# A change to a kernel

A Trainium2 kernel in raw Bass. Each change is traced through the code before it is run; then its result is given, and at the end why.

## The inputs

From the reference program:

~~~python
kernel_name = 'mk_decoder_postln_d2_seqx_r8_d26d7b'
~~~

The reference program's inputs, by name, type and shape:

~~~text
x: float32 [8, 256, 256]
ctx_2048: float32 [8, 64, 256]
L0_attn_in_proj_w: float32 [10272, 256]
L0_attn_conv_w: float32 [6144, 1, 4]
L0_attn_conv_b: float32 [6144]
L0_attn_dt_bias: float32 [32]
L0_attn_A_log: float32 [32]
L0_attn_D: float32 [32]
L0_attn_norm_w: float32 [4096]
L0_attn_out_proj_w: float32 [256, 4096]
L0_xattn_Wq: float32 [256, 256]
L0_xattn_bq: float32 [256]
L0_xattn_Wkv: float32 [256, 512]
L0_xattn_bkv: float32 [512]
L0_xattn_Wp: float32 [256, 256]
L0_xattn_bp: float32 [256]
L0_ffn_gate_w: float32 [704, 256]
L0_ffn_up_w: float32 [704, 256]
L0_ffn_down_w: float32 [256, 704]
L0_ffn_gate_s: float32 [704]
L0_ffn_up_s: float32 [704]
L0_ffn_down_s: float32 [256]
L1_attn_w_norm: float32 [256]
L1_attn_w_qkv: float32 [384, 256]
L1_attn_w_out: float32 [256, 256]
L1_xattn_Wq: float32 [256, 256]
L1_xattn_Wk: float32 [256, 256]
L1_xattn_Wv: float32 [256, 256]
L1_ffn_gate_w: float32 [64, 256]
L1_ffn_w_gate_up: float32 [64, 352, 256]
L1_ffn_w_down: float32 [64, 256, 176]
L1_ffn_ws_gate_up: float32 [704, 256]
L1_ffn_ws_down: float32 [256, 352]
~~~

## The kernel

This version passes the check below. Parts that the changes do not touch are left out, as marked.

~~~python
from contextlib import ExitStack
import numpy as np
import concourse.bass as bass
import concourse.mybir as mybir
F32 = mybir.dt.float32
BF16 = mybir.dt.bfloat16
ALU = mybir.AluOpType
ACT = mybir.ActivationFunctionType
AX = mybir.AxisListType
P = 128
E = 256
KE = E // P
B, S = 8, 256
T = B * S
NT = T // P
TPB = S // P
LN_EPS = 1e-5
LEAD = B + 1
H, HP, N, G, CK = 32, 128, 128, 8, 4
I = H * HP
HG = H // G
# ... lines 22 to 27 left out
class Resident:
    def __init__(self, nc, ctx):
        def sb(name, shape, dt):
            return ctx.enter_context(nc.sbuf_tensor(name, shape, dt))
# ... lines 32 to 35 left out
        self.ones = sb("ones", [P, P], F32)
# ... lines 37 to 44 left out
def clear(nc, sems):
    with nc.Block() as block:
        @block.gpsimd
        def _(pool):
            for one in sems:
                pool.sem_clear(one)
def forget(pool, r):
    for one in r.spent:
        pool.sem_clear(one)
    r.spent.clear()
def setup_stage(nc, a, r):
    with ExitStack() as ctx, ExitStack() as ctx2:
# ... lines 57 to 66 left out
        def _(pool):
            pool.memset(r.ident[:], 0.0)
            pool.memset(r.ones[:], 1.0)
# ... lines 70 to 85 left out
        def sb(name, shape, dt=F32):
            return ctx.enter_context(nc.sbuf_tensor(name, shape, dt))
        def sem(name):
            return ctx.enter_context(nc.semaphore(name))
# ... lines 90 to 96 left out
def mamba_dt(nc, a, r, cum_rows, dtc):
    with ExitStack() as ctx, ExitStack() as ctx2:
        ctx.callback(lambda: clear(nc, sems))
        def sb(name, shape, dt=F32):
            return ctx.enter_context(nc.sbuf_tensor(name, shape, dt))
        sems = []
        def sem(name):
            sems.append(ctx.enter_context(nc.semaphore(name)))
            return sems[-1]
# ... lines 106 to 111 left out
        ones = sb("dt_ones", [H, S])
# ... lines 113 to 153 left out
        def _(dve):
            dve.memset(ones[:], 1.0)
# ... lines 156 to 168 left out
            for b in range(B):
                sc = dve.tensor_tensor_scan(both[H:2 * H, b * S:(b + 1) * S], ones[:], raw[:, b * S:(b + 1) * S],
# ... lines 171 to 186 left out
        self.pg, self.q = divmod(at, B // 2)
# ... lines 188 to 204 left out
        def sb(name, shape, dt=F32):
            return ctx.enter_context(nc.sbuf_tensor(f"b{half}_{name}", shape, dt))
        sems = []
        def sem(name):
            sems.append(ctx.enter_context(nc.semaphore(f"b{half}_{name}")))
            return sems[-1]
# ... lines 211 to 288 left out
                    act.activation(pre[s.par][c][:], ps[s.par][c][:], ACT.Identity,
                                   bias=par[s.pg][:, c, CK:CK + 1], scale=par[s.pg][:, c, CK - 1:CK]).then_inc(tapped, 1)
            def silu(s):
                act.wait_ge(crossed, LEAD + s.n - 1)
                for c in range(BC):
                    act.wait_ge(convolved, LEAD + s.n * BC + c + 1)
                    act.activation(bc[s.par][c][:], pre[s.par][c][:], ACT.Silu).then_inc(silued, 1)
            def keep(s):
                act.wait_ge(crossed, LEAD + s.n + 1)
                for u in range(2):
                    ins = act.activation(rows(s, u), pcb[s.par][u][:, 0:TRI], ACT.Copy)
                ins.then_inc(kept, 1)
            def slot(s):
                if s[2]:
                    tap(s[2])
                if s[0]:
                    keep(s[0])
                if s[1]:
                    silu(s[1])
            pair_turns(act, slot, AHEAD)
        @block.vector
        def _(dve):
            dve.drain().then_inc(convolved, LEAD)
            def slot(s):
                s = s[0]
                loads(dve, s)
                for c in range(BC):
                    dve.wait_ge(tapped, LEAD + s.n * BC + c + 1)
                    conv_taps(dve, pre[s.par][c], ps[s.par][c], par[s.pg][:, c, :], 0, None).then_inc(convolved, 1)
            pair_turns(dve, slot, 0)
class Step:
    def __init__(self, g2, pg, two, vb):
        self.g2, self.pg, self.vb, self.two = g2, pg, vb, two
        self.g = g2 * 2 + pg
        self.p = two * 2 + vb
        self.n = self.g * NP + self.p
        self.opens = isinstance(two, int) and self.p == 0
def head_turns(eng, body, group=None):
    def groups(g2, last):
        for pg in range(2):
            if group:
                group(g2, pg)
            before = Step(g2, 0, NP // 2 - 1, 1) if pg else Step(g2 - 1, 1, NP // 2 - 1, 1)
            after = Step(g2, 1, 0, 0) if pg == 0 else (None if last else Step(g2 + 1, 0, 0, 0))
            body(before, Step(g2, pg, 0, 0), Step(g2, pg, 0, 1))
            with eng.Fori(0, NP // 2 - 1) as i:
                body(Step(g2, pg, i, 0), Step(g2, pg, i, 1), Step(g2, pg, i + 1, 0))
                body(Step(g2, pg, i, 1), Step(g2, pg, i + 1, 0), Step(g2, pg, i + 1, 1))
            body(Step(g2, pg, NP // 2 - 1, 0), Step(g2, pg, NP // 2 - 1, 1), after)
    with eng.Fori(0, GH // 2 - 1) as g2:
        groups(g2, False)
    groups(GH // 2 - 1, True)
def mamba_heads(nc, a, r, half, cum_rows, dtc, cb):
    with ExitStack() as ctx, ExitStack() as ctx2:
        ctx.callback(lambda: clear(nc, sems))
        def sb(name, shape, dt=F32):
            return ctx.enter_context(nc.sbuf_tensor(f"h{half}_{name}", shape, dt))
        def psum(name, shape):
            return ctx.enter_context(nc.psum_tensor(f"h{half}_{name}", shape, F32))
        sems = []
        def sem(name):
            sems.append(ctx.enter_context(nc.semaphore(f"h{half}_{name}")))
            return sems[-1]
        XG = 2
        TW = 2 * TPB
        w_in = [sb(f"w{i}", [P, KE, HG, XG, HP], F32) for i in range(2)]
        w_out = [sb(f"wo{i}", [P, HG, E]) for i in range(2)]
        par = [sb(f"par{i}", [P, HG, NPAR]) for i in range(2)]
        dskip = [sb(f"d{i}", [P, HG]) for i in range(2)]
        cumb = [sb(f"cumb{i}", [P, HG, 2, S]) for i in range(2)]
        sel = [sb(f"sel{i}", [P, TW, 2, HG]) for i in range(2)]
        decay = [sb(f"decay{i}", [P, 2, TRI]) for i in range(HG)]
        pre = [sb(f"pre{i}", [P, 2, S]) for i in range(2)]
        xs = [sb(f"xs{i}", [P, 2 * S]) for i in range(HG)]
        gate = [sb(f"gate{i}", [P, 2 * S]) for i in range(HG)]
        halves = sb("halves", [P, HG])
        tz = [sb(f"tz{i}", [P, 2 * S]) for i in range(2)]
        tx = [sb(f"tx{i}", [P, 2 * S]) for i in range(2)]
        xt = [sb(f"xt{i}", [P, TW, HP]) for i in range(2)]
        mix = [sb(f"mix{i}", [P, 2, TRI]) for i in range(2)]
# ... lines 369 to 374 stand in the diff
        pz = psum("pz", [P, 2 * S])
        pxt = psum("pxt", [P, TW, HP])
        py = psum("py", [P, 2, S])
        po = [psum(f"po{i}", [P, TPB, E]) for i in range(2)]
        pss = psum("pss", [P, 512])
        loaded = [sem(f"loaded{i}") for i in range(2)]
        cums = [sem(f"cums{i}") for i in range(2)]
        scaled = sem("wout_scaled")
        picked = sem("picked")
        argued = sem("argued")
        decayed = sem("decayed")
        projected = sem("projected")
        gprojected = sem("gprojected")
        tapped = sem("tapped")
        gated = sem("gated")
        opened = sem("opened")
        tanhed = sem("tanhed")
        convolved = sem("convolved")
        silued = sem("silued")
        turned = sem("turned")
        weighed = sem("weighed")
        matched = sem("matched")
# ... lines 397 to 402 stand in the diff
        added = sem("added")
        block = ctx2.enter_context(nc.Block())
        def head(cur, nxt, j):
            step, j = (cur, j) if j < HG else (nxt, j - HG)
            return (step, j, step.n * HG + j) if step and j >= 0 else None
        def slot(parts, cur, nxt, j):
            for ahead, part in parts:
                at = head(cur, nxt, j + ahead)
                if at:
                    part(*at)
        @block.sync
        def _(sp):
            def group(g2, pg):
                sp.wait_ge(added, LEAD + (g2 * 2 + pg - 1) * NP)
                g = (g2 * 2 + pg) * 2 + half
                sp.dma_start(w_in[pg][:], a["w_xg"][g]).then_inc(loaded[pg], 16)
                sp.dma_start(w_out[pg][:], a["w_out"][g]).then_inc(loaded[pg], 16)
                sp.dma_start(par[pg][:], a["h_par"][g]).then_inc(loaded[pg], 16)
                sp.dma_start(dskip[pg][:], a["d_skip"][g].partition_broadcast(P)).then_inc(loaded[pg], 16)
            def cum(s):
                sp.wait_ge(argued, LEAD + (s.n - 1) * HG)
                sp.dma_start(cumb[s.vb][:].rearrange("p j u l -> p j (u l)"),
                             cum_rows[bass.ds((s.g * 2 + half) * HG, HG), bass.ds(s.p * 2 * S, 2 * S)].partition_broadcast(P)).then_inc(cums[s.vb], 16)
            with sp.Fori(0, GH // 2) as g2:
                for pg in range(2):
                    group(g2, pg)
                    with sp.Fori(0, NP // 2) as two:
                        for vb in range(2):
                            cum(Step(g2, pg, two, vb))
# ... lines 432 to 438 stand in the diff
            pool.drain().then_inc(rooted, LEAD - 1)
            def group(g2, pg):
                pool.wait_ge(loaded[pg], (g2 + 1) * 64)
                pool.tensor_tensor(dskip[pg][:], dskip[pg][:], halves[:], ALU.mult)
                pool.tensor_tensor(w_out[pg][:], w_out[pg][:], par[pg][:, :, CK + 1:CK + 2].to_broadcast([P, HG, E]),
                                   ALU.mult).then_inc(scaled, 1)
            def argue(s, j, h):
                pool.wait_ge(cums[s.vb], (s.g * (NP // 2) + s.two + 1) * 16)
                pool.wait_ge(picked, LEAD + s.n + 1)
                for u in range(2):
                    pool.tensor_scalar(decay[j][:, u, 0:S], cumb[s.vb][:, j, u, :], sel[s.vb][:, u * TPB, 1, j:j + 1], 0.0,
                                       ALU.subtract, ALU.min)
                    ins = pool.tensor_scalar(decay[j][:, u, S:TRI], cumb[s.vb][:, j, u, P:S], sel[s.vb][:, u * TPB + 1, 1, j:j + 1], 0.0,
                                             ALU.subtract, ALU.min)
                ins.then_inc(argued, 1)
            def match(s, j, h):
                pool.wait_ge(scanned, LEAD + h - 1)
                pool.wait_ge(decayed, LEAD + h + 1)
                cbj = cb[:, bass.ds(s.p * GH + j, 1), :, :].rearrange("p a u l -> p (a u) l")
                pool.tensor_tensor(mix[j % 2][:], decay[j][:], cbj, ALU.mult).then_inc(matched, 1)
            def root(s):
# ... lines 460 to 466 stand in the diff
                        root(prev)
                    slot(parts, cur, nxt, j)
            for j in range(-3, 0):
                slot(parts, Step(0, 0, 0, 0), None, j)
            head_turns(pool, body, group)
            root(Step(GH // 2 - 1, 1, NP // 2 - 1, 1))
        @block.tensor
        def _(pe):
            for one in (projected, gprojected, turned, scanned, outed):
                pe.drain().then_inc(one, LEAD)
            def project(s, j, h):
                if s.opens and j == 0:
                    pe.wait_ge(loaded[s.pg], (s.g2 + 1) * 64)
                pe.wait_ge(convolved, LEAD + h - 1)
                for k in range(KE):
                    mm = pe.matmul(px[j % 2][:].rearrange("p u l -> p (u l)"), w_in[s.pg][:, k, j, 0, :],
                                   r.xT[:, k, bass.ds(s.p * 2 * S, 2 * S)], start=(k == 0), stop=(k == KE - 1))
                mm.then_inc(projected, 1)
                pe.wait_ge(opened, LEAD + h)
                for k in range(KE):
                    mm = pe.matmul(pz[:], w_in[s.pg][:, k, j, 1, :], r.xT[:, k, bass.ds(s.p * 2 * S, 2 * S)],
                                   start=(k == 0), stop=(k == KE - 1))
                mm.then_inc(gprojected, 1)
            def scan(s, j, h):
                pe.wait_ge(weighed, LEAD + h + 1)
                pe.wait_ge(matched, LEAD + h + 1)
                pe.wait_ge(finished, LEAD + h)
                for u in range(2):
                    pe.matmul(py[:, u, :], xt[j % 2][:, u * TPB, :], mix[j % 2][:, u, 0:S], start=True, stop=False)
                    mm = pe.matmul(py[:, u, P:S], xt[j % 2][:, u * TPB + 1, :], mix[j % 2][:, u, S:TRI], start=False, stop=True)
                mm.then_inc(scanned, 1)
            def turn(s, j, h):
                pe.wait_ge(silued, LEAD + h + 1)
                pe.wait_ge(weighed, LEAD + h)
                for t in range(TW):
                    mm = pe.transpose(pxt[:, t, :], xs[j][:, t * P:(t + 1) * P], r.ident[:])
# ... lines 503 to 517 stand in the diff
                for j in range(HG):
                    slot(parts, cur, nxt, j)
            for j in range(-3, 0):
                slot(parts, Step(0, 0, 0, 0), None, j)
            head_turns(pe, body)
        @block.scalar
        def _(act):
            for one in (decayed, gated, tapped, tanhed, squared, weighed):
                act.drain().then_inc(one, LEAD)
            def decays(s, j, h):
                act.wait_ge(argued, LEAD + h + 1)
# ... lines 529 to 535 stand in the diff
                    act.wait_ge(loaded[s.pg], (s.g2 + 1) * 64)
                act.wait_ge(projected, LEAD + h + 1)
                act.wait_ge(silued, LEAD + h - 1)
                act.activation(pre[j % 2][:], px[j % 2][:], ACT.Identity,
                               bias=par[s.pg][:, j, CK:CK + 1], scale=par[s.pg][:, j, CK - 1:CK]).then_inc(tapped, 1)
                act.wait_ge(gprojected, LEAD + h + 1)
                act.wait_ge(opened, LEAD + h - 1)
                act.activation(tz[j % 2][:], pz[:], ACT.Tanh, scale=0.5).then_inc(gated, 1)
            def weigh(s, j, h):
                act.wait_ge(scanned, LEAD + h - 1)
                act.wait_ge(turned, LEAD + h + 1)
                for t in range(TW):
                    ins = act.activation(xt[j % 2][:, t, :], pxt[:, t, :], ACT.Copy, scale=sel[s.vb][:, t, 0, j:j + 1])
                ins.then_inc(weighed, 1)
            def tanh(s, j, h):
                act.wait_ge(convolved, LEAD + h + 1)
                act.activation(tx[j % 2][:], pre[j % 2][:].rearrange("p u l -> p (u l)"), ACT.Tanh, scale=0.5).then_inc(tanhed, 1)
            parts = ((2, decays), (0, square), (3, activate), (2, weigh), (3, tanh))
            def body(prev, cur, nxt):
                for j in range(HG):
                    slot(parts, cur, nxt, j)
            for j in range(-3, 0):
                slot(parts, Step(0, 0, 0, 0), None, j)
            head_turns(act, body)
        @block.vector
        def _(dve):
            for one in po:
                dve.memset(one[:], 0.0)
            dve.memset(pss[:, 0:TW], 0.0)
            for one in (picked, convolved, opened, silued, finished):
                dve.drain().then_inc(one, LEAD)
            dve.drain().then_inc(vared, LEAD - 1)
            dve.drain().then_inc(added, LEAD - 1)
            def select(s):
                for t in range(TW):
                    ins = dve.tensor_copy(sel[s.vb][:, t, :, :],
                                          dtc[:, bass.ds(s.p * TW + t, 1), :].rearrange("p a (c h) -> p (a c) h", c=2)[:, :, bass.ds((s.g * 2 + half) * HG, HG)])
                ins.then_inc(picked, 1)
            def conv(s, j, h):
                if s.opens and j == 0:
                    dve.wait_ge(loaded[s.pg], (s.g2 + 1) * 64)
                dve.wait_ge(tapped, LEAD + h + 1)
                conv_taps(dve, pre[j % 2], px[j % 2], par[s.pg][:, j, :], 0, None).then_inc(convolved, 1)
            def open_(s, j, h):
                dve.wait_ge(gated, LEAD + h + 1)
                dve.scalar_tensor_tensor(out=gate[j][:], in0=tz[j % 2][:], scalar=1.0, in1=pz[:],
                                         op0=ALU.add, op1=ALU.mult).then_inc(opened, 1)
            def silu(s, j, h):
                dve.wait_ge(tanhed, LEAD + h + 1)
                dve.scalar_tensor_tensor(out=xs[j][:], in0=tx[j % 2][:], scalar=1.0, in1=pre[j % 2][:].rearrange("p u l -> p (u l)"),
                                         op0=ALU.add, op1=ALU.mult).then_inc(silued, 1)
            def finish(s, j, h):
                if j == 0:
                    dve.wait_ge(scaled, LEAD + s.g + 1)
                dve.wait_ge(scanned, LEAD + h + 1)
                dve.scalar_tensor_tensor(out=y[:], in0=xs[j][:], scalar=dskip[s.pg][:, j:j + 1], in1=py[:].rearrange("p u l -> p (u l)"),
                                         op0=ALU.mult, op1=ALU.add)
                dve.drain()
                dve.wait_ge(outed, LEAD + h - 1)
                dve.tensor_tensor(hh[j % 2][:], y[:], gate[j][:], ALU.mult).then_inc(finished, 1)
            def variance(s):
                dve.wait_ge(outed, LEAD + (s.n + 1) * HG)
                dve.wait_ge(rooted, LEAD + s.n)
                dve.tensor_scalar(var[:], pss[:, 0:TW], 1.0 / GS, 4 * MAMBA_EPS, ALU.mult, ALU.add).then_inc(vared, 1)
            def add(s):
                dve.wait_ge(rooted, LEAD + s.n + 1)
                for t in range(TW):
                    row = r.x[:, bass.ds(s.p * TW + t, 1), :].rearrange("p a e -> p (a e)")
                    ins = dve.scalar_tensor_tensor(out=row, in0=po[t // TPB][:, t % TPB, :], scalar=rstd[:, t:t + 1], in1=row,
                                                   op0=ALU.mult, op1=ALU.add)
                ins.then_inc(added, 1)
            def body(prev, cur, nxt):
                for j in range(HG):
                    finish(*head(cur, nxt, j))
                    if j == 0:
                        variance(prev)
                    slot(((2, silu),), cur, nxt, j)
                    if j == 0:
                        if nxt:
                            select(nxt)
                        add(prev)
# ... lines 617 to 629 left out
        def sb(name, shape, dt=F32):
            return ctx.enter_context(nc.sbuf_tensor(f"{tag}_{name}", shape, dt))
# ... lines 632 to 688 left out
XH, XD = 16, E // 16
M = B * 64
KM = M // P
QS = 64
# ... lines 693 to 704 left out
        def sb(name, shape, dt=F32):
            return ctx.enter_context(nc.sbuf_tensor(name, shape, dt))
# ... lines 707 to 714 left out
def xattn0_context(nc, a, r, keysT, vals, wq, wp, bq, bp):
    with ExitStack() as ctx, ExitStack() as ctx2:
        ctx.callback(lambda: clear(nc, sems))
        def sb(name, shape, dt=F32):
            return ctx.enter_context(nc.sbuf_tensor("xc_" + name, shape, dt))
# ... lines 720 to 722 left out
        def sem(name):
            sems.append(ctx.enter_context(nc.semaphore("xc_" + name)))
            return sems[-1]
# ... lines 726 to 731 left out
        parts = sb("parts", [P, KM * XH, QS], BF16)
# ... lines 733 to 760 left out
        def _(pe):
# ... lines 762 to 772 left out
            for m in range(KM):
                for h2 in range(XH // 2):
                    at = m * XH + 2 * h2
                    mm = pe.transpose(pt[m][:, h2 * P:(h2 + 1) * P],
                                      parts[:, at:at + 2, :].rearrange("p a c -> p (a c)"), r.identb[:])
# ... lines 778 to 785 left out
        def _(dve):
            dve.wait_ge(loaded, 9 * 16)
            dve.memset(parts[:], 0.0)
# ... lines 789 to 802 left out
            for part in range(3):
                dve.drain()
                dve.tensor_copy(parts[:, :, part * XD:(part + 1) * XD], resh)
                dve.drain()
                if part < 2:
                    dve.tensor_tensor(resh, resh, parts[:, :, part * XD:(part + 1) * XD], ALU.subtract)
# ... lines 809 to 836 left out
def xattn0_queries(nc, a, r, keysT, vals, wq, wp, bq, bp):
    with ExitStack() as ctx:
        def sb(name, shape, dt=F32):
            return ctx.enter_context(nc.sbuf_tensor("xq_" + name, shape, dt))
        def psum(name, shape, dt=F32):
            return ctx.enter_context(nc.psum_tensor("xq_" + name, shape, dt))
        def sem(name):
            r.spent.append(ctx.enter_context(nc.semaphore("xq_" + name)))
            return r.spent[-1]
# ... lines 846 to 866 left out
        po = [psum(f"po{i}", [P, TPB, E]) for i in range(2)]
# ... lines 868 to 880 left out
        scaled = sem("scaled")
        oturned = sem("oturned")
        okept = sem("okept")
        outed = sem("outed")
# ... lines 885 to 893 left out
        def _(sp):
# ... lines 895 to 898 left out
            for one in r.sums:
                sp.dma_start(one.rearrange("(n p) e -> p n e", p=P),
# ... lines 901 to 905 left out
        def _(pe):
            for sm in (queried, qturned, scored, pturned, mixed, oturned, outed):
# ... lines 908 to 942 left out
            def mix(s, m, n):
                u, h = divmod(m, XH)
                pe.wait_ge(pkept, LEAD + n + 1)
                if m == 0:
                    pe.wait_ge(scaled, LEAD + s.b - 1)
                for c in range(KM):
                    mm = pe.matmul(po[s.par][:, u, h * XD:(h + 1) * XD], prT[m % 2][:, c * P:(c + 1) * P],
                                   vals[:, c, h * XD:(h + 1) * XD], start=(c == 0), stop=(c == KM - 1))
                mm.then_inc(mixed, 1)
            def oturn(s, last):
                pe.wait_ge(scaled, LEAD + s.b + 1)
# ... lines 954 to 959 left out
            def out(s, u):
# ... lines 961 to 964 left out
                if u == TPB - 1:
                    mm.then_inc(outed, 1)
# ... lines 967 to 1037 left out
        def _(dve):
            for sm in (quantised, topped, rounded, scaled, added):
# ... lines 1040 to 1069 left out
            def normalise(s):
# ... lines 1071 to 1074 left out
                dve.tensor_tensor(o[:].rearrange("p u (h d) -> p (u h) d", d=XD), po[s.par][:].rearrange("p u (h d) -> p (u h) d", d=XD),
                                  inv[:, :, None].to_broadcast([P, TH, XD]), ALU.mult).then_inc(scaled, 1)
            def add(s):
                dve.wait_ge(outed, LEAD + s.b + 1)
# ... lines 1079 to 1108 left out
def ffn0_stage(nc, a, r):
    C = 512
    with ExitStack() as ctx:
        def sb(name, shape, dt=F32):
            return ctx.enter_context(nc.sbuf_tensor("fa_" + name, shape, dt))
        def psum(name, shape, dt=F32):
            return ctx.enter_context(nc.psum_tensor("f0_" + name, shape, dt))
        def sem(name):
            return ctx.enter_context(nc.semaphore("f0_" + name))
# ... lines 1118 to 1124 left out
        pg = [psum(f"pg{i}", [P, C]) for i in range(2)]
        pu = [psum(f"pu{i}", [P, C]) for i in range(2)]
        po = [psum(f"po{i}", [P, 512]) for i in range(2)]
        loaded = sem("loaded")
        scaled = sem("scaled")
# ... lines 1130 to 1132 left out
        outed = sem("outed")
# ... lines 1134 to 1143 left out
        def _(pe):
            pe.drain().then_inc(outed, LEAD)
            pe.wait_ge(loaded, 80)
            with pe.Fori(0, T // C) as c:
# ... lines 1148 to 1155 left out
                pe.wait_ge(scaled, 1)
                for t in range(C // P):
                    pe.wait_ge(added, LEAD + ((C // P) * c + t - 1 if t >= 2 else (C // P) * c))
                    for f in range(FT):
                        mm = pe.matmul(po[t % 2][:, 0:E], hid[:, f, t * P:(t + 1) * P], wd[:, f, :],
                                       start=(f == 0), stop=(f == FT - 1))
                    mm.then_inc(outed, 1)
# ... lines 1163 to 1171 left out
        def _(dve):
            for one in (hidden, added):
                dve.drain().then_inc(one, LEAD)
            dve.wait_ge(loaded, 80)
            dve.tensor_tensor(wd[:], wd[:], dscl[:, None, :].to_broadcast([P, FT, E]), ALU.mult).then_inc(scaled, 1)
            with dve.Fori(0, T // C) as c:
                for f in range(FT):
                    dve.wait_ge(silued, FT * c + f + 1)
                    dve.wait_ge(outed, LEAD + (C // P) * c)
                    dve.scalar_tensor_tensor(out=hid[:, f, :], in0=pu[f % 2][:], scalar=scl[:, 1, f:f + 1], in1=sg[f % 2][:],
                                             op0=ALU.mult, op1=ALU.mult).then_inc(hidden, 1)
                for t in range(C // P):
                    dve.wait_ge(outed, LEAD + (C // P) * c + t + 1)
                    row = r.x[:, bass.ds(c * (C // P) + t, 1), :].rearrange("p a e -> p (a e)")
                    dve.tensor_tensor(row, po[t % 2][:, 0:E], row, ALU.add).then_inc(added, 1)
AH, AKV = 32, 8
AD = E // AH
# ... lines 1189 to 1195 left out
        def sb(name, shape, dt=F32):
            return ctx.enter_context(nc.sbuf_tensor("a1_" + name, shape, dt))
# ... lines 1198 to 1202 left out
def attn1_weights(nc, a, r, wqkv, wout, wscale):
    with ExitStack() as ctx:
        def sb(name, shape, dt=F32):
            return ctx.enter_context(nc.sbuf_tensor("aw_" + name, shape, dt))
        def sem(name):
            return ctx.enter_context(nc.semaphore("aw_" + name))
# ... lines 1209 to 1221 left out
        def _(pe):
            pe.wait_ge(summed, 1)
            pe.matmul(ps[:, 0:2], r.ones[:], sums[:], start=True, stop=True).then_inc(spread, 1)
# ... lines 1225 to 1267 left out
def attn1_tokens(nc, a, r, wqkv, wout, wscale):
    with ExitStack() as ctx:
        def sb(name, shape, dt=F32):
            return ctx.enter_context(nc.sbuf_tensor("at_" + name, shape, dt))
        def psum(name, shape, dt=F32):
            return ctx.enter_context(nc.psum_tensor("at_" + name, shape, dt))
        def sem(name):
            return ctx.enter_context(nc.semaphore("at_" + name))
        PARTS = 6
# ... lines 1277 to 1284 left out
        sqs = sb("sqs", [P, TPB, E])
# ... lines 1286 to 1314 left out
        po = [psum(f"po{i}", [P, 2, S]) for i in range(2)]
# ... lines 1316 to 1318 left out
        squared = sem("squared")
# ... lines 1320 to 1344 left out
        outed = sem("outed")
# ... lines 1346 to 1390 left out
        def _(pe):
            for sm in (iturned, projected, pturned, scored, qturned, tscored, mixed, mturned, oturned, outed):
# ... lines 1393 to 1451 left out
            def tscore(s, m):
# ... lines 1453 to 1462 left out
                else:
                    view = bank[:].rearrange("p (i t) -> p i t", i=4)
                    pe.matmul(view, r.identb[:], causalT[:, None, :].to_broadcast([P, 4, P]), start=True, stop=False, skip_group_check=True)
                    for j, kv in enumerate(kvs):
                        mm = pe.matmul(view[:, 2 * j:2 * j + 2, :], kT[s.par][lo:lo + 64, kv, P:S], qmT[s.par][lo:lo + 64, 2 * kv:2 * kv + 2, P:S],
                                       start=False, stop=True, skip_group_check=True)
                mm.then_inc(tscored, 1)
            def mix(s, m):
# ... lines 1471 to 1476 left out
                for j, kv in enumerate(kvs):
                    at = VW * ((kv % 2) * 2 + par)
                    if kt == 0:
                        mm = pe.matmul(po[n % 2][at:at + VW, :, :], val[s.par][:, 0, kv, :], ex[m % 4][:].rearrange("p (i t) -> p i t", i=2),
                                       start=True, stop=False, skip_group_check=True)
                    else:
                        mm = pe.matmul(po[n % 2][at:at + VW, :, P:S], val[s.par][:, 1, kv, :],
                                       ex[m % 4][:, j * S:(j + 1) * S].rearrange("p (i t) -> p i t", i=2),
                                       start=False, stop=True, skip_group_check=True)
# ... lines 1486 to 1500 left out
            def out(s):
# ... lines 1502 to 1506 left out
                mm.then_inc(outed, 1)
# ... lines 1508 to 1541 left out
        def _(act):
            for sm in (squared, ikept, pkept, qkept, expd, okept):
                act.drain().then_inc(sm, LEAD)
            def square(s):
                act.wait_ge(varied, LEAD + s.b)
                for u in range(TPB):
                    ins = act.activation(sqs[:, u, :], r.x[:, bass.ds(s.b * TPB + u, 1), :].rearrange("p a e -> p (a e)"),
                                         ACT.Square, accum_out=ss[:, u:u + 1])
                ins.then_inc(squared, 1)
# ... lines 1551 to 1597 left out
        def _(dve):
# ... lines 1599 to 1602 left out
            def variance(s):
                dve.wait_ge(squared, LEAD + s.b + 1)
# ... lines 1605 to 1641 left out
            def thirds(src, parts):
                for n, part in enumerate(parts):
# ... lines 1644 to 1649 left out
            def splits(s, part):
                kind, u = divmod(part, 2)
                if kind == 1:
                    src = rot[:, u, AH:AH + AKV, :]
                    parts = [kp[:, u, :, 0, AD * n:AD * (n + 1)] for n in range(PARTS)]
                    order, copies = (0, 1, 3), ((2, 0), (4, 0), (5, 1))
                else:
                    src, parts = rot[:, u, 0:AH, :], [qp[s.par][:, u, :, AD * n:AD * (n + 1)] for n in range(PARTS)]
                    order, copies = (0, 2, 4), ((1, 0), (3, 0), (5, 2))
                dve.wait_ge(pturned, LEAD + s.b * NB)
                thirds(src, [parts[at] for at in order])
                for dst, src2 in copies:
                    ins = dve.tensor_copy(parts[dst], parts[src2])
# ... lines 1663 to 1679 left out
            def mcopy(s, n):
                dve.wait_ge(mixed, LEAD + s.b * NI + (n + 1) * GI)
                dve.wait_ge(mturned, LEAD + s.b * NGRP + n - 1)
                dve.tensor_copy(mT[n % 2][:], po[n % 2][:]).then_inc(mcopied, 1)
# ... lines 1684 to 1702 left out
            def add(s):
                dve.wait_ge(outed, LEAD + s.b + 1)
# ... lines 1705 to 1752 left out
BH, BD = 32, 8
# ... lines 1754 to 1759 left out
        def sb(name, shape, dt=F32):
            return ctx.enter_context(nc.sbuf_tensor("xs_" + name, shape, dt))
# ... lines 1762 to 1766 left out
def xattn1_context(nc, a, r, keysT, vals, wq):
    with ExitStack() as ctx:
        def sb(name, shape, dt=F32):
            return ctx.enter_context(nc.sbuf_tensor("xe_" + name, shape, dt))
        def sem(name):
            return ctx.enter_context(nc.semaphore("xe_" + name))
# ... lines 1773 to 1775 left out
        sq = sb("sq", [P, B, BH, BD])
# ... lines 1777 to 1786 left out
        squared = sem("squared")
# ... lines 1788 to 1825 left out
        def _(act):
            act.wait_ge(squared, 1)
# ... lines 1828 to 1832 left out
        def _(dve):
# ... lines 1834 to 1840 left out
            for rows, bs in halves:
                dve.tensor_tensor(sq[rows, bs], kk[rows, bs], kk[rows, bs], ALU.mult)
            dve.drain()
            for rows, bs in halves:
                dve.tensor_reduce(ss[rows, :], sq[rows, bs].rearrange("p b h d -> p (b h) d"), AX.X, ALU.add)
            dve.drain()
            dve.tensor_scalar(ss[:], ss[:], 1.0 / BD, RMS_EPS, ALU.mult, ALU.add).then_inc(squared, 1)
# ... lines 1848 to 1860 left out
def xattn1_queries(nc, a, r, keysT, vals, wq):
    with ExitStack() as ctx:
        def sb(name, shape, dt=F32):
            return ctx.enter_context(nc.sbuf_tensor("xr_" + name, shape, dt))
        def psum(name, shape, dt=F32):
            return ctx.enter_context(nc.psum_tensor("xr_" + name, shape, dt))
        def sem(name):
            return ctx.enter_context(nc.semaphore("xr_" + name))
# ... lines 1869 to 1872 left out
        sq = sb("sq", [P, TPB, E])
# ... lines 1874 to 1886 left out
        po = [psum(f"po{i}", [P, 2, S]) for i in range(2)]
# ... lines 1888 to 1891 left out
        squared = sem("squared")
# ... lines 1893 to 1917 left out
        def _(pe):
# ... lines 1919 to 1945 left out
            def mix(s, m, n):
# ... lines 1947 to 1950 left out
                for p in range(2):
                    pair = 2 * m + p
                    at = PAD * (pair % 4)
                    mm = pe.matmul(po[half][at:at + PAD, (pair // 4) % 2, :], va[s.par][:, pair, :],
# ... lines 1955 to 1990 left out
        def _(act):
# ... lines 1992 to 2008 left out
            def root(s):
                act.wait_ge(squared, LEAD + s.b + 1)
# ... lines 2011 to 2040 left out
        def _(dve):
            for sm in (squared, normed, mkept, divided):
                dve.drain().then_inc(sm, LEAD)
            dve.wait_ge(cleared, 1)
            def square(s):
# ... lines 2046 to 2048 left out
                dve.tensor_tensor(sq[:], q[:], q[:], ALU.mult)
                dve.drain()
                dve.tensor_reduce(ss[:], sq[:].rearrange("p u (h d) -> p (u h) d", d=BD), AX.X, ALU.add)
                dve.drain()
                dve.tensor_scalar(ss[:], ss[:], 1.0 / BD, RMS_EPS, ALU.mult, ALU.add).then_inc(squared, 1)
# ... lines 2054 to 2060 left out
            def mkeep(s, half):
                dve.wait_ge(mixed, LEAD + s.b * NI + (half + 1) * (NI // 2))
                dve.wait_ge(mturned, LEAD + s.b * 2 + half - 1)
                dve.tensor_copy(mT[:, half], po[half][:]).then_inc(mkept, 1)
# ... lines 2065 to 2097 left out
NE, TOPK = 64, 6
# ... lines 2099 to 2111 left out
        def sb(name, shape, dt=F32):
            return ctx.enter_context(nc.sbuf_tensor("ro_" + name, shape, dt))
        def sem(name):
            r.spent.append(ctx.enter_context(nc.semaphore("ro_" + name)))
            return r.spent[-1]
# ... lines 2117 to 2205 left out
        def sb(name, shape, dt=F32):
            return ctx.enter_context(nc.sbuf_tensor("moe_" + name, shape, dt))
# ... lines 2208 to 2218 left out
def plan_stage(nc, a, r, chosen, slots, ends, rounds, expert, held):
    with ExitStack() as ctx:
        def sb(name, shape, dt=F32):
            return ctx.enter_context(nc.sbuf_tensor("pl_" + name, shape, dt))
        def sem(name):
            r.spent.append(ctx.enter_context(nc.semaphore("pl_" + name)))
            return r.spent[-1]
        HT = NT // 2
        onesb = sb("onesb", [P, P], BF16)
        before = sb("before", [P, P], BF16)
# ... lines 2229 to 2232 left out
        ones = sb("ones", [P, NE])
# ... lines 2234 to 2272 left out
        def _(dve):
            dve.memset(count[:, 0, :], 0.0)
            dve.memset(ones[:], 1.0)
# ... lines 2276 to 2288 left out
            dve.tensor_tensor_scan(upto[:], ones[:], tiles[:], 0.0, ALU.mult, ALU.add)
# ... lines 2290 to 2319 left out
def experts_stage(nc, a, r, aug, slots, ends, rounds, expert, held):
# ... lines 2321 to 2323 left out
    with ExitStack() as ctx:
        def sb(name, shape, dt=F32):
            return ctx.enter_context(nc.sbuf_tensor("ex_" + name, shape, dt))
        def psum(name, shape, dt=F32):
            return ctx.enter_context(nc.psum_tensor("ex_" + name, shape, dt))
        def sem(name):
            return ctx.enter_context(nc.semaphore("ex_" + name))
# ... lines 2331 to 2345 left out
        pg = [psum(f"pg{i}", [P, C]) for i in range(NB)]
        ph = [psum(f"ph{i}", [P, C]) for i in range(NB)]
        po = [psum(f"po{i}", [P, 512]) for i in range(2)]
# ... lines 2349 to 2369 left out
        outed = sem("outed")
# ... lines 2371 to 2389 left out
        def _(sp):
# ... lines 2391 to 2402 left out
            with sp.Fori(0, NE // HELD - 1) as past:
                for s in range(HELD):
                    gone = sp.value_load(ends[0:1, bass.ds(past * HELD + s, 1)], min_val=1, max_val=TILES)
                    sp.wait_ge(outed, LEAD + gone)
# ... lines 2407 to 2431 left out
        def _(pe):
            for one in (outed, hturned, gated, xturned, souted):
                pe.drain().then_inc(one, LEAD)
            pe.wait_ge(sloaded, 64)
            for e in range(2):
                with pe.Fori(0, NC // 2) as i:
# ... lines 2438 to 2445 left out
                    for v in range(2):
                        pe.wait_ge(shidden, LEAD + n + v + 1)
                        for t in range(U):
                            pe.wait_ge(sadded, LEAD + ((n + v) * U + t - 1 if (t >= 2 or v) else n * U))
                            pe.matmul(po[t % 2][:, 0:E], hid[v][:, 0, t * P:(t + 1) * P], wsd[e][:, 0, :], start=True, stop=False)
                            pe.matmul(po[t % 2][:, 0:E], hid[v][0:FR, 1, t * P:(t + 1) * P], wsd[e][0:FR, 1, :],
# ... lines 2452 to 2475 left out
            def down(j, n):
# ... lines 2477 to 2479 left out
                for c in range(2):
                    mm = pe.matmul(po[n][:, 0:E], hT[n][:, c, :], wd[:, bass.ds(lane, 1), c, :].rearrange("p a e -> p (a e)"),
                                   start=(c == 0), stop=(c == 1))
                mm.then_inc(outed, 1)
# ... lines 2484 to 2498 left out
        def _(act):
            for one in (xkept, hkept):
                act.drain().then_inc(one, LEAD)
# ... lines 2502 to 2522 left out
            def hkeep(j, n):
                act.wait_ge(hturned, LEAD + j + 1)
                act.wait_ge(outed, LEAD + j - 1)
# ... lines 2526 to 2544 left out
        def _(dve):
            for one in (shidden, sadded, hidden, weighed):
                dve.drain().then_inc(one, LEAD)
            for e in range(2):
                with dve.Fori(0, NC // 2) as i:
# ... lines 2550 to 2555 left out
                    for v in range(2):
                        for t in range(U):
                            dve.wait_ge(souted, LEAD + (n + v) * U + t + 1)
                            row = r.x[:, bass.ds((i * 2 + v) * U + t, 1), :].rearrange("p a e -> p (a e)")
                            dve.tensor_tensor(row, po[t % 2][:, 0:E], row, ALU.add).then_inc(sadded, 1)
# ... lines 2561 to 2571 left out
            def weigh(j, n, i):
                dve.wait_ge(outed, LEAD + j + 1)
                dve.tensor_scalar(y[n][:], po[n][:, 0:E], wt[i][:, 0:1], None, ALU.mult).then_inc(weighed, 1)
# ... lines 2575 to 2601 left out
def layouts(i):
# ... lines 2603 to 2613 left out
    o["h_par"] = conv[:I].reshape(G, HG, P, NPAR).transpose(0, 2, 1, 3)
    o["w_xg"] = np.stack([wx.reshape(G, HG, HP, KE, P), gate.reshape(G, HG, HP, KE, P)], 2).transpose(0, 5, 4, 1, 2, 3)
    o["w_out"] = i["L0_attn_out_proj_w"].T.reshape(G, HG, P, E).transpose(0, 2, 1, 3)
    o["d_skip"] = i["L0_attn_D"].reshape(G, HG)
# ... lines 2618 to 2655 left out
~~~

## The check

Each version is built for the chip and then run in the instruction-level simulator with its race detector on. The run must end, and the outputs must be finite and agree with the reference within bounds. A version can fail by a data race, a semaphore race, a deadlock, NaN or inf, wrong values, a read of memory that it has not written, or a refusal by the build. The simulator fills memory that was never written with NaN and refuses most reads of bytes that still belong to an earlier tile.

## Change 1, to the kernel above

~~~diff
--- before.py
+++ after.py
@@ -369,6 +369,7 @@
         y = sb("y", [P, 2 * S])
         hh = [sb(f"h{i}", [P, 2 * S]) for i in range(2)]
         sq = [sb(f"sq{i}", [P, 2 * S]) for i in range(2)]
+        sqs = sb("sqs", [P, 2 * S])
         var = sb("var", [P, TW])
         rstd = sb("rstd", [P, TW])
         px = [psum(f"px{i}", [P, 2, S]) for i in range(2)]
@@ -397,6 +398,7 @@
         scanned = sem("scanned")
         finished = sem("finished")
         squared = sem("squared")
+        pooled = sem("pooled")
         outed = sem("outed")
         vared = sem("vared")
         rooted = sem("rooted")
@@ -432,7 +434,7 @@
             sp.wait_ge(added, LEAD + GH * NP)
         @block.gpsimd
         def _(pool):
-            for one in (scaled, matched, argued):
+            for one in (scaled, matched, argued, pooled):
                 pool.drain().then_inc(one, LEAD)
             pool.memset(halves[:], 0.5)
             pool.drain()
@@ -460,7 +462,14 @@
                 pool.wait_ge(vared, LEAD + s.n + 1)
                 pool.wait_ge(added, LEAD + s.n)
                 pool.tensor_tensor(rstd[:], var[:], r.mhalf[:, 0:TW], ALU.pow).then_inc(rooted, 1)
-            parts = ((2, match), (3, argue))
+            def pool_squares(s, j, h):
+                pool.wait_ge(squared, LEAD + h + 1)
+                if j == 0:
+                    pool.wait_ge(outed, LEAD + s.n * HG)
+                    pool.tensor_copy(sqs[:], sq[0][:]).then_inc(pooled, 1)
+                else:
+                    pool.tensor_tensor(sqs[:], sqs[:], sq[j % 2][:], ALU.add).then_inc(pooled, 1)
+            parts = ((0, pool_squares), (2, match), (3, argue))
             def body(prev, cur, nxt):
                 for j in range(HG):
                     if j == 0:
@@ -503,15 +512,17 @@
                 mm.then_inc(turned, 1)
             def out(s, j, h):
                 pe.wait_ge(finished, LEAD + h + 1)
-                pe.wait_ge(squared, LEAD + h + 1)
                 if j == 0:
                     pe.wait_ge(added, LEAD + s.n)
                     pe.wait_ge(scaled, LEAD + s.g + 1)
                 for t in range(TW):
-                    pe.matmul(po[t // TPB][:, t % TPB, :], hh[j % 2][:, t * P:(t + 1) * P], w_out[s.pg][:, j, :],
-                              start=(j == 0 and t % TPB == 0), stop=(j == HG - 1), skip_group_check=True)
-                    mm = pe.matmul(pss[:, t:t + 1], sq[j % 2][:, t * P:(t + 1) * P], r.ones[:, 0:1],
-                                   start=(j == 0 and t == 0), stop=(j == HG - 1), skip_group_check=True)
+                    mm = pe.matmul(po[t // TPB][:, t % TPB, :], hh[j % 2][:, t * P:(t + 1) * P], w_out[s.pg][:, j, :],
+                                   start=(j == 0 and t % TPB == 0), stop=(j == HG - 1), skip_group_check=True)
+                if j == HG - 1:
+                    pe.wait_ge(pooled, LEAD + h + 1)
+                    for t in range(TW):
+                        mm = pe.matmul(pss[:, t:t + 1], sqs[:, t * P:(t + 1) * P], r.ones[:, 0:1],
+                                       start=(t == 0), stop=True, skip_group_check=True)
                 mm.then_inc(outed, 1)
             parts = ((3, project), (1, scan), (2, turn), (0, out))
             def body(prev, cur, nxt):
@@ -529,7 +540,7 @@
                 act.activation(decay[j][:], decay[j][:], ACT.Exp).then_inc(decayed, 1)
             def square(s, j, h):
                 act.wait_ge(finished, LEAD + h + 1)
-                act.wait_ge(outed, LEAD + h - 1)
+                act.wait_ge(pooled, LEAD + h - 1)
                 act.activation(sq[j % 2][:], hh[j % 2][:], ACT.Square).then_inc(squared, 1)
             def activate(s, j, h):
                 if s.opens and j == 0:
~~~

### Trace

1. The diff, in order.
- `sqs`, `[P, 2*S]` fp32: 2048 bytes per partition of new SBUF.
- New semaphore `pooled`, raised to LEAD = 9 by a Pool drain.
- Pool gains `pool_squares` at offset 0, ahead of `match` (2) and `argue` (3). It waits on `squared`, and at j = 0 on `outed`. It reads `sq[j % 2]` and writes `sqs`.
- PE `out`: the `squared` wait is gone, the four `po` matmuls stay, and the `pss` matmuls run only at j = 3 from `sqs`, after a `pooled` wait.
- Act `square`: its `outed` wait becomes a `pooled` wait.

2. Space and legality. HG = 4. The printed tiles of this stage come to roughly 103 KB: w_in 16384, w_out 8192, cumb 16384, decay 12288, xs and gate 16384, and the rest smaller. Resident tiles are partly left out, so no full total can be formed, but 2 KB is small growth. The new Pool operands are all SBUF fp32, so the ban on GpSimd touching PSUM is not met.

3. PSUM values. Does dropping the accumulation over j break `pss`? At j = 3, t = 0 has `start=True` and clears the bank's written bits. t = 1, 2, 3 use `start=False` on their own columns, find clear bits and overwrite. Each column is the partition sum of `sqs`, which holds the squares of heads 0 to 3. This is the same mathematical sum as before. `skip_group_check=True` is kept. `variance` waits `outed, LEAD + (s.n + 1) * HG`, and the fourth increment sits on the last `pss` matmul, so it reads complete data.

4. WAR on `pss`. Could step n's matmuls overwrite values that `variance(prev)` still reads? `out` at j = 0 waited `added, LEAD + s.n`, and on DVE the add follows `variance(prev)` through `rooted`. The matmuls at j = 3 are later still on PE, so that is ordered.

5. The removed `squared` wait. `finish(h)` overwrites `hh[j % 2]`, read by `square(h-2)` on Act. The old order came through `outed`. Is another left? `finish(h)` waits `scanned, LEAD + h + 1`, and `scan(h)` waits `weighed, LEAD + h + 1`. `weigh(h)` has offset 2, so Act issues it in slot h-2, after `square(h-2)` in the parts tuple. Act is strict FIFO, and its batched increments already cover earlier work. For h = 2: square(0), weigh(2), scan(2), finish(2). The path covers the last head too.

6. `sq` reuse. `square(h)` waits `pooled >= LEAD + h - 1`, which is `pool_squares(h-2)` finished. At h = 0 and 1 this asks for 8 and 9, met by the drain. The reader of the same parity buffer is therefore done.

7. `sqs` against PE. The copy at j = 0 waits `outed >= LEAD + s.n * HG`, so the previous step's readers have finished. At j = 3 PE waits `pooled >= LEAD + h + 1`, so it reads the sum after the fourth update.

8. Deadlock? Pool slot h waits for squared(h), from finish(h), from scan(h), from matched(h), which Pool issued in slot h-2. Before square(h) Act runs decays(h+2), needing argue(h+2) from Pool slot h-1. PE's out(3) waits for pool_squares(3), first in that Pool slot; before it PE needs scan(4) and match(4), issued in slot 2. Pool at the next j = 0 needs out(3), already reachable. Pool, PE, Act and DVE form no cycle here, in the first trip or in a loop trip.

9. Semaphore hygiene. `pooled` is raised by Pool alone, and `sem()` appends it to the list cleared after the block. No second incrementer appears.

10. Pool against itself. `pool.tensor_tensor(sqs[:], sqs[:], sq[j % 2][:], ALU.add)` reads what the preceding `pool_squares` wrote. There is no drain and no own wait on `pooled`. Does any chain close it? Steady state: pool_squares(h+1) waits squared(h+1). Act slot h+1 runs decays(h+3) before square(h+1), with `act.wait_ge(argued, LEAD + h + 1)` at head h+3. argue(h+3) is in Pool slot h, after pool_squares(h). Batched `argued` increments already stand for the earlier Pool writes of `argue`, so this completion covers pool_squares(h). The chain closes for h = 0, a middle trip, and the step boundaries.

11. The last step has `nxt` None. Pool slots are: slot 0 squares(0), match(2), argue(3); slot 1 squares(1), match(3); slot 2 squares(2); slot 3 squares(3). squares(1) is still covered, since Act slot 1 does decays(3). For squares(2), Act slot 2 has no decays. square(2) waits finished(2) and `pooled >= LEAD + h - 1`, which means squares(0) only. finished(2) comes from scanned(2), from matched(2) in Pool slot 0. match(3) serves scan(3), which nothing behind squared(2) waits for. DVE's outed wait in finish(2) reaches out(0), and out(0) has no wait on `pooled`. So squares(1) writing `sqs` and squares(2) reading it have no semaphore path.

12. squares(3): squared(3) needs finished(3), scanned(3), matched(3) from Pool slot 1, and pooled through squares(1). squares(2) is reached by none of these, and the two adds are adjacent on the Pool queue. This is a read-after-write and a write-after-write on the same 2048 bytes per partition.

13. Does queue order suffice? The Trainium skill, "GPSIMD Engine Reference", says completion gates whoever waits on the semaphore and does not hold back the next Pool instruction. Its measured stale case is a different core's partitions; here each core rereads its own 16, so the chip might deliver the right values. That page does not state that one core's pushed writes land before its next read. The kernel puts `pool.drain()` after `pool.memset(halves[:], 0.5)` and `dve.drain()` between writing and reading `y`. Same-engine dependence is thus treated as needing order, and the new adds have none in the tail.

14. Weighing. Values, PSUM bits, WAR on `hh` and progress all hold. The remaining fault is Pool's accumulation into `sqs`, ordered only by the `argued` detour and unordered for the last step's heads 2 and 3. It depends on no data. The forecast is a reported data race, with doubt over whether the detector accepts Pool's own program order on equal partitions.

Verdict before the run: it fails with a data race (chance of passing: 36 in 100).

### Result

The version failed with a data race.

~~~text
RaceCondition: Single-core race (core 0)
READ(h0_sqs) without proper synchronization with prior op WRITE(h0_sqs) which is Pool instruction #452, but this READ is only synchronized with Pool instructions through #451.
Prior Instruction I-1975 :  PL TensorTensor wait:S[h0_squared]>=71 out=[dt.float32@h0_sqs_set:[[512, 128], [1, 512]]] in=[dt.float32@h0_sqs_set:[[512, 128], [1, 512]], dt.float32@h0_sq1_set:[[512, 128], [1, 512]]] op=AluOpType.add  update:S[h0_pooled]++1
Current Instruction I-1980 :  PL TensorTensor wait:S[h0_squared]>=72 out=[dt.float32@h0_sqs_set:[[512, 128], [1, 512]]] in=[dt.float32@h0_sqs_set:[[512, 128], [1, 512]], dt.float32@h0_sq0_set:[[512, 128], [1, 512]]] op=AluOpType.add  update:S[h0_pooled]++1
~~~

## Trying a fix

Step 11 found this fault. Both instructions are Pool adds on `h0_sqs`: the prior waits `squared` >= 71, head 61; the current waits >= 72, head 62, heads 1 and 2 of the last step. A wait on `pooled` supplies the order, for head 63 too.

~~~diff
--- before.py
+++ after.py
@@ -469,4 +469,5 @@
                     pool.tensor_copy(sqs[:], sq[0][:]).then_inc(pooled, 1)
                 else:
+                    pool.wait_ge(pooled, LEAD + h)
                     pool.tensor_tensor(sqs[:], sqs[:], sq[j % 2][:], ALU.add).then_inc(pooled, 1)
             parts = ((0, pool_squares), (2, match), (3, argue))
~~~

After `pool_squares` of head h-1, `pooled` stands at LEAD + h, so each add now starts only after the previous write of `sqs` has completed. The awaited increment is earlier on the same queue, so no cycle arises, and later increments follow the wait. The copy at j = 0 is already ordered through `outed`. Remaining risks are a fault hidden in the last two heads or in the second half; the same code ran clean for 62 heads, so a pass is likely. Chance of passing: 92 in 100.

The patched version passed the check.

The run confirms that the add is ordered for heads 62 and 63 and that both halves pass; it was not run on a chip. The wait cures the fault, since it orders a real dependence. For the earlier heads it repeats an order that `argued` already gave. What it gives up is that the adds for heads 62 and 63, which waited only on `squared`, could start before the add ahead of each had completed. The copy at j = 0 needs no mending.

## Why change 1 failed

The deciding rule comes from the message: Pool's own order does not synchronise a read with a prior Pool write. Before the change PE accumulated the sum over heads in `pss`.

The GPSIMD page reports stale reads when a different core wrote the partitions. Both adds cover the same 128 partitions from the same start, so each core rereads its own share; likely only the checker objects.

The trace in hindsight. The forecast was right. Step 11 decided it: it followed the last step and saw that "Act slot 2 has no decays". The result settles step 14's doubt whether the detector accepts Pool's program order on equal partitions: it does not. That the first report falls in the last step fits step 10's detour covering the earlier adds. Step 12's pair, heads 62 and 63, was not reached in the failing run; in the patched version the same wait closes it, at 72.

To carry over. When an instruction on Pool, Act or DVE reads or rewrites what an earlier instruction on the same engine wrote, check that a drain or a semaphore wait orders the two, directly or through a chain over other engines, and trace the last pass, where look-ahead parts that ordered it by accident have run out.
